# Causal linear attention with a top-2 mixture-of-experts feed-forward layer

A Trainium2 kernel in raw Bass, and a series of changes to it. Each change is traced through the code, then its result is given.

The kernel handles 2048 tokens as 16 chunks of 128, in groups of four. For each chunk the tensor engine projects into `qkv_ps`, the scalar engine fills `eqk`, `rqk` and `v1`, the vector engine forms the features in `qk`, and GpSimd forms the outer products in `kv` that the tensor engine prefix-sums and `attend` consumes. Routing picks two experts per token, GpSimd scatters the normalised rows to `zbuf`, and a pipelined `tiles` loop runs the expert matmuls over tiles of 128 rows. The expert outputs are placed in `both`, summed with the normalised rows and normalised again into `out`. Counted semaphores such as `act_in`, `phi_done` and `state_done` order the engines, and small rings of buffers are reused once the awaited counts show that their readers are finished.

## The inputs

The reference program's inputs, by name, type and shape:

~~~text
L0_attn_x: float32 [1, 2048, 128]
L0_attn_Wq: float32 [128, 128]
L0_attn_Wk: float32 [128, 128]
L0_attn_Wv: float32 [128, 128]
L0_attn_Wo: float32 [128, 128]
L0_ffn_router_scale: float32 [128]
L0_ffn_router_w: float32 [128, 8]
L0_ffn_gating_w: float32 [8, 2, 256, 128]
L0_ffn_linear_w: float32 [8, 256, 128]
L0_ffn_per_expert_scale: float32 [8]
~~~

## The kernel

This version passes the check below. Parts that the changes do not touch are left out, as marked.

~~~python
from contextlib import ExitStack
import concourse.bass as bass
from concourse import mybir
from concourse.alu_op_type import AluOpType as ALU
F32 = mybir.dt.float32
F32R = mybir.dt.float32r
BF16 = mybir.dt.bfloat16
I32 = mybir.dt.int32
U32 = mybir.dt.uint32
ACT = mybir.ActivationFunctionType
AX = mybir.AxisListType
P = 128
D = 128
T = 2048
CHUNKS = T // P
GROUP = 4
GROUPS = CHUNKS // GROUP
PAIR = 2
PAIRS = CHUNKS // PAIR
PE_PAIRS = (3, 5, 6, 7)
POOL_PAIRS = (1, 2, 4)
V_PAIR = PAIRS - 1
H, HD = 16, 8
HE = HD + 1
KV = H * HE * HD
HEADS = [(0, 6), (6, 12), (12, 16)]
E, K, HID = 8, 2, 256
HB = HID // P
REGION = T + P
SPARE = E * REGION
BUFS = 16
FULL = T * K // P
TILES = FULL + E - 1
QUOTA = [0]
# ... lines 35 to 37 left out
PHASES = len(QUOTA) - 1
MOST = max(b - a for a, b in zip(QUOTA, QUOTA[1:]))
CUM0 = 4
POW_AT, ROWS_AT = 0, 2
NSPARE = TILES - FULL
PADS = E + NSPARE
ROW = D + 2
LN_EPS, RMS_EPS, DEN_MIN = 1e-5, 1e-6, 1e-6
BELOW = -3.0e38
CONST = {}
# ... lines 48 to 52 left out
NCONST = _at
class Steps:
    def __init__(self, eng, sem):
        self.eng, self.sem, self.base, self.n = eng, sem, 0, 0
    def start(self, base):
        self.base, self.n = base, 0
    def ready(self, last=0):
        self.eng.wait_ge(self.sem, self.base + self.n - last)
    def did(self, ins):
        ins.then_inc(self.sem, 1)
        self.n += 1
    def chain(self, ins):
        self.did(ins)
        self.ready()
def build(nc, xT, x, wqkv, wo, rw, rscale, pes, gate_w, lin_w, consts, out):
    zbuf = nc.dram_tensor("zbuf", (SPARE + NSPARE * P, ROW), F32, kind="Internal").ap()
    both = nc.dram_tensor("both", (K * T + PADS * P, D), F32, kind="Internal").ap()
    with ExitStack() as ctx:
        def sb(name, shape, dt=F32):
            return ctx.enter_context(nc.sbuf_tensor(name, shape, dt))
        def bank(name, shape):
            return ctx.enter_context(nc.psum_tensor(name, shape, F32))
        def sem(name):
            return ctx.enter_context(nc.semaphore(name))
        C = sb("C", [P, NCONST])
        def const(name):
            a, b = CONST[name]
            return C[:, a:b]
# ... lines 81 to 120 left out
        R = {n: sb("r_" + n, [P, GROUP, E]) for n in ("eq1", "key1", "rest", "eq2", "key2")}
# ... lines 122 to 164 left out
        B = [bank(f"bank{i}", [P, 512]) for i in range(8)]
# ... lines 166 to 258 left out
        dve_steps = sem("dve_steps")
        def is_last(g):
            return isinstance(g, int) and g == GROUPS - 1
        def z_of(c):
            return rows[:, c, 0, 0:D]
        def total_of(g):
            c = slice(PAIR * g, PAIR * g + PAIR)
            return sum_ps[g].rearrange("p (c d) -> p c d", d=D) if g in PE_PAIRS else s2[:, c, :]
        def exists(g, m):
            return not isinstance(g, int) or 0 <= GROUP * g + m < CHUNKS
        def groups(eng, step, start=lambda g: None):
# ... lines 270 to 278 left out
        def at(k):
            return slice(k, k + 1) if isinstance(k, int) else bass.ds(k, 1)
        def after(eng, signal, count):
            if not (isinstance(count, int) and count <= 0):
                eng.wait_ge(signal, count)
        def yout_ps(k):
            return B[6 + (k % 2 if k >= QUOTA[-2] else 0)][:, 0:D]
        def rank_of(g):
            return last_rank_ps if g == GROUPS - 1 else rank_ps
        def tiles(eng, *stages, beside=lambda k: None):
            for k in range(TILES + max(lag for lag, _ in stages)):
                for lag, stage in stages:
                    if 0 <= k - lag < TILES:
                        stage(k - lag, (k - lag) % BUFS)
                beside(k)
        block = ctx.enter_context(nc.Block())
        @block.sync
        def _(sp):
# ... lines 297 to 305 left out
            def load(g):
                for j in range(GROUP):
                    n = GROUP * g + j
                    sp.wait_ge(qkv_done, n - GROUP + 1)
                    sp.dma_start(xTs[:, j, :], xT[:, bass.ds(n * P, P)]).then_inc(xT_loaded[j], 16)
# ... lines 311 to 319 left out
            def look_up(k):
                sp.reg_load(rows_at[k % 8], tile_r[0:1, k:k + 1])
            def fetch(k):
                b = k % BUFS
                at = sp.snap(rows_at[k % 8], min_val=0, max_val=SPARE + (NSPARE - 1) * P)
                if k >= BUFS:
                    sp.wait_ge(placed[b], 16 * (k // BUFS))
                sp.dma_start(zin[:, b, :], zbuf[bass.ds(at, P), :]).then_inc(zin_loaded[b], 16)
            def pad():
                sp.wait_ge(cnt_done, 1)
                sp.wait_ge(pads_done, 1)
                end = sp.alloc_register("rows_end")
                for e in range(E):
                    sp.reg_load(end, cnt_i[0:1, e:e + 1])
                    at = sp.snap(end, min_val=0, max_val=SPARE - P)
                    sp.dma_start(zbuf[bass.ds(at, P), :], pads[:, e, :]).then_inc(padded, 16)
                sp.dma_start(zbuf[SPARE:, :].rearrange("(b p) r -> p b r", p=P), pads[:, E:, :]).then_inc(padded, 16)
# ... lines 337 to 362 left out
            for g in range(PAIRS):
                if g == V_PAIR:
                    sp.wait_ge(res_v_done, PAIR)
                else:
                    sp.wait_ge(res_done, PAIR * (g + 1))
                sp.dma_start(out[g * PAIR * P:(g + 1) * PAIR * P, :].rearrange("(c p) d -> p c d", p=P),
                             res[:, g * PAIR:(g + 1) * PAIR, :]).then_inc(stored, 16)
            sp.wait_ge(stored, 16 * PAIRS)
        @block.gpsimd
        def _(pool):
            pool.dma_start(w_r0[:, :], rw).then_inc(wr0_loaded, 16)
            pool.memset(v1[:, :, :], 1.0).then_inc(pool_set_up, 1)
            pool.memset(pads[:, :, :], 0.0).then_inc(pool_set_up, 1)
            pool.wait_ge(c_loaded, 16)
            pool.wait_ge(pool_set_up, 2)
            pool.tensor_copy(pads[:, :, D + 1].bitcast(I32), const("pad"))\
                .then_inc(pads_done, 1)
            def outer(g, m):
                n, s = GROUP * g + m, m % GROUP
                pool.wait_ge(phi_done, n + 1)
                after(pool, pre_done, 3 * (n - GROUP + 1))
                a = v1[:, n % (2 * GROUP), :].rearrange("p (h e) -> p h e", e=HE).unsqueeze(3).to_broadcast([P, H, HE, HD])
                b = qk[:, s, D:2 * D].rearrange("p (h d) -> p h d", d=HD).unsqueeze(2).to_broadcast([P, H, HE, HD])
                pool.tensor_tensor(kv[:, s, :].rearrange("p (h e d) -> p h e d", e=HE, d=HD), a, b,
                                   ALU.mult).then_inc(kv_done, 1)
            def roots(g):
                pool.wait_ge(vare_done, g + 1)
                pool.tensor_tensor(root[:, g], vare[:, g],
                                   const("half").rearrange("p (k c) -> p k c", k=2), ALU.pow).then_inc(root_done, 1)
            def root_of_last(i):
                pool.wait_ge(vare_done, GROUPS + i)
                pool.tensor_tensor(root[:, GROUPS - 1, i], vare[:, GROUPS - 1, i], const("half")[:, 0:GROUP],
                                   ALU.pow).then_inc(root_done, 1)
            def scatter(g, part=range(GROUP)):
                pool.wait_ge(route_done, g + 1)
                for j in part:
                    for r in range(K):
                        pool.indirect_dma_start(
                            zbuf, bass.IndirectOffsetOnAxis(ap=slot[:, g, r, j:j + 1].bitcast(U32), axis=0),
                            rows[:, GROUP * g + j, r, :], None).then_inc(scattered[g], 16)
            def split_low(parts):
                for e in parts:
                    pool.wait_ge(w_hi_done, e + 1)
                    pool.tensor_tensor(w_lo[:, e, :], w_g[:, e, :], w_hi[:, e, :].bitcast(F32),
                                       ALU.subtract).then_inc(w_lo_done, 1)
            def step(g, m, route):
                low = GROUP * g + m - 4
                w_parts = range(2 * low, 2 * low + 2) if 0 <= low < E // 2 else ()
                if route == 0:
                    if g >= 2:
                        scatter(g - 2, (0,))
                    roots(g - 1)
                if exists(g, m + 2):
                    outer(g, m + 2)
                if w_parts:
                    split_low(w_parts)
                if route == 0 and g >= 2:
                    scatter(g - 2, (1,))
                if route == 2 and g >= 2:
                    scatter(g - 2, (2, 3))
            for m in range(-2, 2):
                step(0, m, None)
            for g in range(GROUPS):
                for m in range(2, 6):
                    step(g, m, m - 2 if g else None)
            last = GROUPS - 1
            root_of_last(0)
            scatter(last - 1, (0, 1))
            root_of_last(1)
            scatter(last - 1, (2, 3))
            def place(k):
                b = k % BUFS
                pool.wait_ge(yout_done, k + 1)
                pool.indirect_dma_start(
                    both, bass.IndirectOffsetOnAxis(ap=zin[:, b, D + 1:D + 2].bitcast(U32), axis=0),
                    yout[:, b, :], None).then_inc(placed[b], 16)
            for k in range(0, POW_AT):
                place(k)
            pool.wait_ge(dlog_done, GROUPS)
            pool.tensor_tensor(R1["elog"][:, :], const("euler"), R1["dlog"][:, :], ALU.pow).then_inc(elog_done, 1)
            for k in range(POW_AT, ROWS_AT):
                place(k)
# ... lines 445 to 447 left out
            def power(g):
                c = slice(PAIR * g, PAIR * g + PAIR)
                pool.wait_ge(fvar_done, g + 1)
                pool.tensor_tensor(frs[:, c], fvar[:, c], const("half")[:, 0:PAIR], ALU.pow).then_inc(frs_done, 1)
            def add(g):
                c = slice(PAIR * g, PAIR * g + PAIR)
                pool.wait_ge(pl_loaded[g], 16)
                pool.tensor_tensor(s1[:, c, :], pl[:, c, 0, :], pl[:, c, 1, :], ALU.add).then_inc(s1_done, 1)
            for g in range(PAIRS + 2):
                if g in POOL_PAIRS:
                    add(g)
                if g >= 2:
                    power(g - 2)
        @block.tensor
        def _(pe):
            def project(g, m):
                n = GROUP * g + m
                pe.wait_ge(xT_loaded[m % GROUP], 16 * (g + m // GROUP + 1))
                after(pe, act_in, 3 * n)
                pe.matmul(qkv_ps[:, 0:3 * D], xTs[:, m % GROUP, :], w_qkv[:, :], start=True, stop=True)\
                  .then_inc(qkv_done, 1)
            def prefix(g, m):
                n, s = GROUP * g + m, m % GROUP
                pe.wait_ge(phi_done, n + 1)
                after(pe, qT_done, n)
                pe.transpose(qT_ps, qk[:, s, 0:D], const("ident")).then_inc(qTp_done, 1)
                pe.wait_ge(kv_done, n + 1)
                for b, (h0, h1) in enumerate(HEADS):
                    after(pe, pre_used, 3 * (n - 1) + b + 1 if not isinstance(g, int) or n else 0)
                    c0, c1 = h0 * HE * HD, h1 * HE * HD
                    pe.matmul(pre_ps[b][:, 0:c1 - c0], const("tri"), kv[:, s, c0:c1], start=True, stop=True)\
                      .then_inc(pre_done, 1)
            def state(g, m):
                n, s = GROUP * g + m, m % GROUP
                pe.wait_ge(state_used, n + 1)
                pe.matmul(state_ps, qk[:, s, D:2 * D], v1[:, n % (2 * GROUP), :], start=False, stop=False,
                          skip_group_check=True).then_inc(state_done, 1)
            def inter(g, m):
                n = GROUP * g + m
                pe.wait_ge(qT_done, n + 1)
                after(pe, o_done, n)
                pe.matmul(inter_ps, qT[:, m % 2, :], state_m[:, m % 2, :], start=True, stop=True)\
                  .then_inc(inter_done, 1)
            def turn_o(g, m):
                n = GROUP * g + m
                pe.wait_ge(o_done, n + 1)
                after(pe, y_used, n)
                pe.transpose(oT_ps, o[:, m % 2, :], const("ident")).then_inc(oTp_done, 1)
            def put_out(g, m):
                n = GROUP * g + m
                pe.wait_ge(oT_done, n + 1)
                pe.matmul(y_ps, const("ident"), xs[:, at(n), :].rearrange("p c d -> p (c d)"),
                          start=True, stop=False)
                pe.matmul(y_ps, oT[:, m % 2, :], w_o[:, :], start=False, stop=True).then_inc(y_done, 1)
            def turn_z(g):
                pe.wait_ge(z_done, GROUP * g + GROUP)
                for i in range(GROUP):
                    t = pe.transpose(turn_ps[:, i * P:(i + 1) * P], z_of(GROUP * g + i), const("ident"))
                t.then_inc(zTp_done, 1)
            def logits(g):
                pe.wait_ge(zT_done, g + 1)
                for i in range(GROUP):
                    t = pe.matmul(lg_ps[:, E * i:E * i + E], zT[:, i, :], w_r[:, :], start=True, stop=True)
                t.then_inc(lg_done, 1)
            def turn_last_z():
                pe.wait_ge(z_done, CHUNKS - GROUP // 2)
                pe.wait_ge(v_z_done, GROUP // 2)
                for i in range(GROUP):
                    t = pe.transpose(last_turn_ps[:, i * P:(i + 1) * P], z_of(CHUNKS - GROUP + i), const("ident"))
                t.then_inc(zTp_done, 1)
            def last_logits():
                pe.wait_ge(zT_done, GROUPS)
                for i in range(GROUP):
                    t = pe.matmul(last_lg_ps[:, E * i:E * i + E], zT[:, i, :], w_r[:, :], start=True, stop=True)
                t.then_inc(lg_done, 1)
            def ranks(g):
                pe.wait_ge(ind_done, g + 1)
                if g:
                    pe.wait_ge(rank_used, g)
                to = rank_of(g)
                pe.matmul(to, const("ones")[0:1, :],
                          base[0:1, :].unsqueeze(1).to_broadcast([1, GROUP + 1, E]), start=True, stop=False)
                n = GROUP * E
                pe.matmul(to[:, 0:n], stri_b[:, :], ind[:, :], start=False, stop=False)
                for by in range(1, GROUP + 1):
                    mm = pe.matmul(to[:, by * E:], ones_b[:, :], ind[:, 0:n + E - by * E], start=False,
                                   stop=by == GROUP)
                mm.then_inc(rank_done, 1)
            def clear_state():
                pe.wait_ge(c_loaded, 16)
                pe.wait_ge(set_up, 1)
                pe.matmul(state_ps, zero[:, 0:P], zero[:, :], start=True, stop=False, skip_group_check=True)\
                  .then_inc(state_zero, 1)
            pe.wait_ge(w_loaded, 16)
            def step(g, m, route):
                if route == 2:
                    if exists(g, m - 1):
                        prefix(g, m - 1)
                    if exists(g, m + 3):
                        project(g, m + 3)
                    pe.wait_ge(qT_done, GROUP * g + m if exists(g, m - 1) else CHUNKS)
                    turn_z(g - 1)
                    state(g, m - 1)
# ... lines 551 to 586 left out
            def look_up(k):
                if k in QUOTA:
                    pe.wait_ge(table_done, QUOTA.index(k) + 1)
                pe.reg_load(expert[k % 4], tile_e[0:1, at(k)])
            def expert_of(k):
                return pe.snap(expert[k % 4], min_val=0, max_val=E - 1)
            def turn_in(k, b):
                pe.wait_ge(zin_loaded[b], 16 * (k // BUFS + 1))
                pe.transpose(zinT_ps[b % 2][:, 0:P], zin[:, b, 0:D], const("ident")).then_inc(zinTp_done, 1)
# ... lines 596 to 606 left out
            def output(k, b):
                e = expert_of(k)
                pe.wait_ge(actT_done, k + 1)
                if k == QUOTA[-2]:
                    pe.wait_ge(rank_used, GROUPS)
                after(pe, yout_done, k if k <= QUOTA[-2] else k - 1)
                for h in range(HB):
                    mm = pe.matmul(yout_ps(k), actT[:, b % 2, h, :],
                                   w_l[:, bass.ds(e * (HB * D) + h * D, D)], start=(h == 0), stop=(h == HB - 1))
                mm.then_inc(yp_done, 1)
            def turn_act(k, b):
                pe.wait_ge(act_done, k + 1)
                for h in range(HB):
                    mm = pe.transpose(actT_ps[b % 2][:, h * P:(h + 1) * P], act[:, b % 2, h * P:(h + 1) * P],
                                      const("ident"))
                mm.then_inc(actTp_done, 1)
            def beside(k):
                if k == 1:
                    turn_last_z()
                if k == 2:
                    last_logits()
                if k == 4:
                    ranks(last)
            pe.wait_ge(w_lo_done, E)
            pe.wait_ge(wl_loaded, 16)
            pe.wait_ge(act_in, 3 * CHUNKS)
            pe.wait_ge(rank_used, last)
            look_up(0)
            tiles(pe, (0, turn_in), (1, gates), (3, output), (2, turn_act), beside=beside)
            pe.wait_ge(yout_done, TILES)
            for g in PE_PAIRS:
                c = slice(PAIR * g, PAIR * g + PAIR)
                pe.matmul(sum_ps[g], const("ident"), z_of(c),
                          start=True, stop=False)
            for g in PE_PAIRS:
                c = slice(PAIR * g, PAIR * g + PAIR)
                pe.wait_ge(pl_loaded[g], 16)
                pe.matmul(sum_ps[g], const("ident"), pl[:, c, 0, :], start=False, stop=False)
                pe.matmul(sum_ps[g], const("ident"), pl[:, c, 1, :], start=False, stop=True).then_inc(sum_done, 1)
        @block.scalar
        def _(ac):
            def inputs(g, m):
                n = GROUP * g + m
                ac.wait_ge(qkv_done, n + 1)
                after(ac, phi_done, n - 1)
                ac.activation(eqk[:, m % 2, :], qkv_ps[:, 0:2 * D], ACT.Exp).then_inc(act_in, 1)
                ac.activation(rqk[:, m % 2, :], qkv_ps[:, 0:2 * D], ACT.Relu).then_inc(act_in, 1)
                after(ac, state_done, n - 2 * GROUP + 1)
                after(ac, kv_done, n - 2 * GROUP + 1)
                ac.activation(v1[:, n % (2 * GROUP), :].rearrange("p (h e) -> p h e", e=HE)[:, :, 0:HD],
                              qkv_ps[:, 2 * D:3 * D].rearrange("p (h d) -> p h d", d=HD),
                              ACT.Copy).then_inc(act_in, 1)
            def copy_qT(g, m):
                n = GROUP * g + m
                ac.wait_ge(qTp_done, n + 1)
                after(ac, inter_done, n - 1)
                ac.copy(qT[:, m % 2, :], qT_ps).then_inc(qT_done, 1)
            def copy_oT(g, m):
                n = GROUP * g + m
                ac.wait_ge(oTp_done, n + 1)
                after(ac, y_done, n - 1)
                ac.copy(oT[:, m % 2, :], oT_ps).then_inc(oT_done, 1)
            def copy_y(g, m):
                n = GROUP * g + m
                ac.wait_ge(y_done, n + 1)
                after(ac, z_done, n - 2 * GROUP + 1)
                ac.activation(y[:, n % (2 * GROUP), :], y_ps, ACT.Identity,
                              accum_out=ysum[:, n:n + 1]).then_inc(y_used, 1)
            def spread(g, chunks=range(GROUP)):
                ac.wait_ge(negm_done, g + 2 if is_last(g) and GROUP - 1 in chunks else g + 1)
                for c in range(GROUP * g + chunks[0], GROUP * g + chunks[-1] + 1):
                    after(ac, ssq_done, c)
                    ac.activation(junk[:, :], y[:, c % (2 * GROUP), :], ACT.Square, bias=negm[:, c:c + 1],
                                  accum_out=ssq[:, c:c + 1]).then_inc(ssq_done, 1)
            def normalise(g, chunks=range(GROUP)):
                ac.wait_ge(shift_done, g + 1)
                ac.wait_ge(root_done, g + 1)
                for i in chunks:
                    c = GROUP * g + i
                    ac.activation(rows[:, c, :, 0:D],
                                  y[:, c % (2 * GROUP), :].unsqueeze(1).to_broadcast([P, K, D]), ACT.Identity,
                                  bias=shift[:, c:c + 1], scale=root[:, g, 0, i:i + 1]).then_inc(z_done, 1)
            def copy_zT(g):
                ac.wait_ge(zTp_done, g + 1)
                ac.copy(zT[:, :, :].rearrange("p c t -> p (c t)"), turn_ps[:, :]).then_inc(zT_done, 1)
            def copy_last_zT():
                ac.wait_ge(zTp_done, GROUPS)
                ac.copy(zT[:, :, :].rearrange("p c t -> p (c t)"), last_turn_ps).then_inc(zT_done, 1)
            def copy_logits(g):
                ac.wait_ge(lg_done, g + 1)
                ac.copy(lgs[:, :, :].rearrange("p c e -> p (c e)"), last_lg_ps if is_last(g) else lg_ps)\
                  .then_inc(lgs_done, 1)
            def exp_logits(g):
                ac.wait_ge(dlog_done, g + 1)
                ac.activation(R1["elog"][:, :], R1["dlog"][:, :], ACT.Exp).then_inc(elog_done, 1)
            def split_weights(i):
                ac.wait_ge(wg_loaded[i], 16)
                for e in range(i * E // GROUP, (i + 1) * E // GROUP):
                    ac.copy(w_hi[:, e, :], w_g[:, e, :]).then_inc(w_hi_done, 1)
# ... lines 706 to 750 left out
            def split_zin(k, b):
                ac.wait_ge(zinTp_done, k + 1)
                ac.copy(zin_hi[:, b % 2, :], zinT_ps[b % 2][:, 0:P]).then_inc(zin_hi_done, 1)
            def gelu_gate(k, b):
                ac.wait_ge(gate_done, k + 1)
                ac.activation(gelu[:, b % 2, :], gate_ps[b % 2][:, 0:HID], ACT.Gelu_apprx_tanh).then_inc(gelu_done, 1)
            def copy_actT(k, b):
                ac.wait_ge(actTp_done, k + 1)
                ac.copy(actT[:, b % 2, :, :].rearrange("p h t -> p (h t)"), actT_ps[b % 2][:, 0:HID])\
                  .then_inc(actT_done, 1)
            def beside(k):
                if k == 0:
                    ac.preload_act_table_set("gelu_apprx_tanh_and_others")
                    normalise(last, ahead)
                if k == 1:
                    copy_last_zT()
                if k == 2:
                    copy_logits(last)
            tiles(ac, (0, split_zin), (1, gelu_gate), (2, copy_actT), beside=beside)
            for g in range(V_PAIR):
                ac.wait_ge(fshift_done, g + 1)
                ac.wait_ge(frs_done, g + 1)
                for j in range(PAIR):
                    i = PAIR * g + j
                    ac.activation(res[:, i, :], total_of(g)[:, j, :], ACT.Identity, bias=fshift[:, i:i + 1],
                                  scale=frs[:, i:i + 1]).then_inc(res_done, 1)
        @block.vector
        def _(ve):
            st = Steps(ve, dve_steps)
            for c in cum:
                st.did(ve.memset(c[:, :], 0.0))
            st.did(ve.memset(done_rows[:, :, :], 0.0))
            ve.memset(zero[:, :], 0.0).then_inc(set_up, 1)
            ve.wait_ge(c_loaded, 16)
            ve.tensor_copy(stri_b[:, :], const("stri")).then_inc(set_up, 1)
            ve.tensor_copy(ones_b[:, :], const("ones")).then_inc(set_up, 1)
            ve.tensor_copy(rows[:, :, :, D + 1].bitcast(I32),
                           const("tok").rearrange("p (c r) -> p c r", r=K)).then_inc(set_up, 1)
            ve.wait_ge(wr_loaded, 32)
            ve.wait_ge(wr0_loaded, 16)
            ve.wait_ge(rs_loaded, 16)
            ve.tensor_scalar(w_r[:, :], w_r0[:, :], w_rs[:, 0:1], None, ALU.mult).then_inc(set_up, 1)
            st.chain(ve.tensor_copy(base[:, :], const("ebase")))
            def heads(t, n=H):
                return t.rearrange("p (h e) -> p h e", e=HE)
            def features(g, m):
                n, s = GROUP * g + m, m % GROUP
                ve.wait_ge(act_in, 3 * (n + 1))
                after(ve, state_done, n - GROUP + 1)
                after(ve, kv_done, n - GROUP + 1)
                ve.scalar_tensor_tensor(out=qk[:, s, :], in0=eqk[:, m % 2, :], scalar=1.0, in1=rqk[:, m % 2, :],
                                        op0=ALU.min, op1=ALU.add).then_inc(phi_done, 1)
            def mask_state(g, m):
                n = GROUP * g + m
                if isinstance(g, int) and n < 1:
                    ve.wait_ge(state_zero, 1)
                else:
                    ve.wait_ge(state_done, n)
                after(ve, inter_done, n - 1)
                ve.tensor_tensor(state_m[:, m % 2, :], state_ps, const("block"), ALU.mult).then_inc(state_used, 1)
            def attend(g, m, between):
                n, s = GROUP * g + m, m % GROUP
                q = qk[:, s, 0:D].rearrange("p (h d) -> p h d", d=HD)
                if exists(g, m + 3):
                    features(g, m + 3)
                for b, (h0, h1) in enumerate(HEADS):
                    ve.wait_ge(pre_done, 3 * n + b + 1)
                    if b == 0:
                        after(ve, summed, n)
                    nh = h1 - h0
                    cols = nh * HE * HD
                    ve.tensor_tensor(
                        prod[:, h0 * HE * HD:h1 * HE * HD].rearrange("p (h e d) -> p h e d", e=HE, d=HD),
                        pre_ps[b][:, 0:cols].rearrange("p (h e d) -> p h e d", e=HE, d=HD),
                        q[:, h0:h1, :].unsqueeze(2).to_broadcast([P, nh, HE, HD]), ALU.mult).then_inc(pre_used, 1)
                    between(b)
                ve.wait_ge(pre_used, 3 * (n + 1))
                after(ve, inter_used, n)
                ve.tensor_reduce(num[:, :], prod[:, :].rearrange("p (c d) -> p c d", d=HD), AX.X,
                                 ALU.add).then_inc(summed, 1)
                between(3)
                if exists(g, m + 1):
                    mask_state(g, m + 1)
                between(4)
                ve.wait_ge(inter_done, n + 1)
                ve.wait_ge(summed, n + 1)
                after(ve, o_done, n)
                ve.tensor_tensor(inter_ps, inter_ps, num[:, :], ALU.add).then_inc(inter_used, 1)
                between(5)
                ve.wait_ge(inter_used, n + 1)
                ve.tensor_scalar(den[:, :], heads(inter_ps)[:, :, HD], DEN_MIN, None, ALU.max).then_inc(den_done, 1)
                between(6)
                ve.wait_ge(den_done, n + 1)
                ve.reciprocal(rden[:, :], den[:, :]).then_inc(rden_done, 1)
                between(7)
                ve.wait_ge(rden_done, n + 1)
                after(ve, oTp_done, n - 1)
                ve.tensor_tensor(o[:, m % 2, :].rearrange("p (h d) -> p h d", d=HD), heads(inter_ps)[:, :, 0:HD],
                                 rden[:, :].unsqueeze(2).to_broadcast([P, H, HD]), ALU.mult).then_inc(o_done, 1)
                between(8)
            def by_token(t):
                return t.unsqueeze(2).to_broadcast([P, GROUP, E])
            def by_rank(t):
                return t.unsqueeze(1).to_broadcast([P, K, GROUP, E])
            def tt(out, a, b, op, last=0):
                st.ready(last)
                st.did(ve.tensor_tensor(out, a, b, op))
            def ts(out, a, s1, s2, op0, op1=None, last=0):
                st.ready(last)
                st.did(ve.tensor_scalar(out, a, s1, s2, op0) if op1 is None else
                       ve.tensor_scalar(out, a, s1, s2, op0, op1))
            def reduce(out, a, op, last=0):
                st.ready(last)
                st.did(ve.tensor_reduce(out, a, AX.X, op))
            def inverse(out, a, last=0):
                st.ready(last)
                st.did(ve.reciprocal(out, a))
            def copy(out, a, last=0):
                st.ready(last)
                st.did(ve.tensor_copy(out, a))
            desc = const("desc").rearrange("p (c e) -> p c e", e=E)
            A = {n: t[:, :, :] for n, t in R.items()} | {n: t[:, :] for n, t in R1.items()}
            def cols(g):
                return slice(GROUP * g, GROUP * g + GROUP)
            def mean(g, a, b):
                ve.wait_ge(y_used, GROUP * g + b)
                c = slice(GROUP * g + a, GROUP * g + b)
                ve.tensor_scalar(negm[:, c], ysum[:, c], -1.0 / D, None, ALU.mult).then_inc(negm_done, 1)
            def mean_and_variance(g, i):
                if i == 1:
                    mean(g, 0, GROUP)
                if i == 4:
                    ve.wait_ge(ssq_done, GROUP * g + GROUP)
                    if is_last(g):
                        ve.tensor_scalar(vare[:, g, 0], ssq[:, cols(g)], 1.0 / D, LN_EPS, ALU.mult, ALU.add)\
                          .then_inc(vare_done, 1)
                    else:
                        ts(vare[:, g, 0], ssq[:, cols(g)], 1.0 / D, LN_EPS, ALU.mult, ALU.add)
                if i == 5:
                    if is_last(g):
                        ve.wait_ge(vare_done, GROUPS)
                    inverse(vrec[:, :], vare[:, g, 0])
                if i == 6:
                    tt(vrel[:, :], ssq[:, cols(g)], vrec[:, :], ALU.mult)
                if i == 7:
                    st.ready()
                    ve.tensor_scalar(vare[:, g, 1], vrel[:, :], D * RMS_EPS, None, ALU.add)\
                      .then_inc(vare_done, 1)
            def shifts_of(g):
                ve.wait_ge(root_done, g + 1)
                ve.wait_ge(negm_done, g + 2 if is_last(g) else g + 1)
                ve.tensor_tensor(shift[:, cols(g)], negm[:, cols(g)], root[:, g, 0], ALU.mult)\
                  .then_inc(shift_done, 1)
            def choose(g, i):
                logit = lgs[:, :, :]
                if i == 3:
                    ve.wait_ge(lgs_done, g + 1)
                    reduce(A["m1"], logit, ALU.max)
                if i == 4:
                    tt(A["eq1"], logit, by_token(A["m1"]), ALU.is_equal)
                    tt(A["key1"], A["eq1"], desc, ALU.mult)
                if i == 5:
                    reduce(A["k1"], A["key1"], ALU.max)
                    tt(A["ind1"], desc, by_token(A["k1"]), ALU.is_equal)
                if i == 6:
                    st.ready()
                    st.did(ve.scalar_tensor_tensor(out=A["rest"], in0=A["ind1"], scalar=BELOW, in1=logit,
                                                   op0=ALU.mult, op1=ALU.add))
                    reduce(A["m2"], A["rest"], ALU.max)
                if i == 7:
                    tt(A["eq2"], A["rest"], by_token(A["m2"]), ALU.is_equal)
                    tt(A["key2"], A["eq2"], desc, ALU.mult)
                if i == 8:
                    reduce(A["k2"], A["key2"], ALU.max)
# ... lines 925 to 927 left out
                    ve.tensor_tensor(ind[:, :].rearrange("p (c e) -> p c e", e=E), A["ind1"], A["ind2"],
                                     ALU.add).then_inc(ind_done, 1)
                    st.ready()
                    if is_last(g):
                        ve.wait_ge(root_done, GROUPS + 1)
                    ve.tensor_tensor(A["dlog"], A["gap"], root[:, g, 1], ALU.mult).then_inc(dlog_done, 1)
            def weigh_and_place(g, i):
                if i == 2:
# ... lines 936 to 940 left out
                    st.ready()
                    ve.tensor_copy((base2 if is_last(g) else base)[:, :], rank_of(g)[:, GROUP * E:]).then_inc(rank_used, 1)
                if i == 3:
                    ve.wait_ge(elog_done, g + 1)
# ... lines 945 to 958 left out
            def normalise_behind():
                g = GROUPS - 1
                ve.wait_ge(shift_done, GROUPS)
                for i in behind:
                    c = GROUP * g + i
# ... lines 964 to 967 left out
            def centre(g, i):
                if i == 3:
                    shifts_of(g)
            def table(p, i):
# ... lines 972 to 995 left out
                if i == 3:
                    tt(past[:, 0:n, :], top[0:1, :].unsqueeze(1).to_broadcast([1, n, E]),
                       num_t.unsqueeze(2).to_broadcast([1, n, E]), ALU.is_le)
                    ts(mcum[:, :], cum[3][:, CUM0 - 1:], float(n), None, ALU.min, last=1)
                if i == 4:
                    tt(pskip[:, 0:n, :], past[:, 0:n, :], skip[0:1, :].unsqueeze(1).to_broadcast([1, n, E]),
                       ALU.mult, last=1)
                    tt(taken[:, :], mcum[:, 1:], mcum[:, 0:E], ALU.subtract, last=1)
                    reduce(te_f[:, 0:n], past[:, 0:n, :], ALU.add, last=2)
                if i == 5:
                    reduce(tr_f[:, 0:n], pskip[:, 0:n, :], ALU.add, last=2)
                    ts(tile_e[:, mine], te_f[:, 0:n], float(E - 1), None, ALU.min, last=1)
                    st.ready(2)
                    st.did(ve.scalar_tensor_tensor(out=done_rows[:, p + 1, 0:E], in0=taken[:, :], scalar=float(P),
                                                   in1=done_rows[:, p, 0:E], op0=ALU.mult, op1=ALU.add))
                    st.ready(1)
                    ve.scalar_tensor_tensor(out=tile_r[:, mine], in0=num_r, scalar=done_rows[0:1, p, 0:1],
                                            in1=tr_f[:, 0:n], op0=ALU.add, op1=ALU.add).then_inc(table_done, 1)
            parts = (mean_and_variance, centre, choose, weigh_and_place)
            def step(g, m, route):
                def between(i):
                    if route == 2 and i == 5 and is_last(g):
                        mean(g, 0, GROUP - 1)
                    if route is not None:
                        parts[route](g - 1, i)
                    if route == 1 and is_last(g) and i >= 3:
                        table(0, i - 3)
                if exists(g, m - 1):
                    attend(g, m - 1, between)
                else:
                    if exists(g, m + 2):
                        features(g, m + 2)
                    if isinstance(g, int) and g == 0 and m == 0:
                        mask_state(0, 0)
                    for i in range(9):
                        between(i)
                        if route == 3 and i == 5:
                            mean(g, GROUP - 1, GROUP)
                    if route == 3:
                        mean_and_variance(g, 4)
            groups(ve, step)
            last = GROUPS - 1
            def beside(k):
                if k == 0:
                    for i in (5, 6, 7):
                        mean_and_variance(last, i)
                    shifts_of(last)
# ... lines 1043 to 1055 left out
                if k == 5:
                    for i in (4, 5, 6, 7):
                        weigh_and_place(last, i)
                    ve.wait_ge(rank_used, GROUPS)
                    ve.tensor_copy(cnt_i[:, :], base2[:, :]).then_inc(cnt_done, 1)
                if 6 <= k < 9:
                    table(2, 2 * k - 12)
                    table(2, 2 * k - 11)
            def rest_zin(k, b):
                ve.wait_ge(zin_hi_done, k + 1)
                ve.tensor_tensor(zin_lo[:, b % 2, :], zinT_ps[b % 2][:, 0:P], zin_hi[:, b % 2, :].bitcast(F32),
                                 ALU.subtract).then_inc(zin_lo_done, 1)
            def activate(k, b):
                ve.wait_ge(gelu_done, k + 1)
                ve.scalar_tensor_tensor(out=act[:, b % 2, :], in0=gelu[:, b % 2, :], scalar=zin[:, b, D:D + 1],
                                        in1=gate_ps[b % 2][:, HID:2 * HID], op0=ALU.mult, op1=ALU.mult)\
                  .then_inc(act_done, 1)
            def take(k, b):
                ve.wait_ge(yp_done, k + 1)
                ve.tensor_copy(yout[:, b, :], yout_ps(k)).then_inc(yout_done, 1)
            tiles(ve, (0, rest_zin), (3, take), (1, activate), beside=beside)
            ve.wait_ge(v_z_done, GROUP // 2)
            ve.wait_ge(z_done, CHUNKS - GROUP // 2)
            def total(g):
                c = slice(PAIR * g, PAIR * g + PAIR)
                if g in POOL_PAIRS:
                    ve.wait_ge(s1_done, POOL_PAIRS.index(g) + 1)
                else:
                    ve.wait_ge(pl_loaded[g], 16)
                    ve.tensor_tensor(s1[:, c, :], pl[:, c, 0, :], pl[:, c, 1, :], ALU.add).then_inc(s1v_done, 1)
                    ve.wait_ge(s1v_done, sum(h not in PE_PAIRS + POOL_PAIRS for h in range(g + 1)))
                ve.tensor_tensor(s2[:, c, :], s1[:, c, :], z_of(c), ALU.add).then_inc(s2_done, 1)
            def statistics(g):
                if g in PE_PAIRS:
                    ve.wait_ge(sum_done, PE_PAIRS.index(g) + 1)
                else:
                    ve.wait_ge(s2_done, sum(h not in PE_PAIRS for h in range(g + 1)))
                for j in range(PAIR):
                    ve.bn_stats(fstat[:, PAIR * g + j, :], total_of(g)[:, j, :]).then_inc(fstat_done, 1)
            def aggregate(g):
                ve.wait_ge(fstat_done, PAIR * (g + 1))
                for i in range(PAIR * g, PAIR * g + PAIR):
                    ve.bn_aggr(fmv[:, i, :], fstat[:, i, :]).then_inc(fmv_done, 1)
            def variances(g):
                c = slice(PAIR * g, PAIR * g + PAIR)
                ve.wait_ge(fmv_done, PAIR * (g + 1))
                ve.tensor_scalar(fvar[:, c], fmv[:, c, 1], LN_EPS, None, ALU.add).then_inc(fvar_done, 1)
            def shifts(g):
                c = slice(PAIR * g, PAIR * g + PAIR)
                ve.wait_ge(frs_done, g + 1)
                ve.scalar_tensor_tensor(out=fshift[:, c], in0=fmv[:, c, 0], scalar=-1.0, in1=frs[:, c],
                                        op0=ALU.mult, op1=ALU.mult).then_inc(fshift_done, 1)
            for g in range(PAIRS + 2):
                if g < PAIRS and g not in PE_PAIRS:
# ... lines 1110 to 1119 left out
            for j in range(PAIR):
                i = PAIR * V_PAIR + j
                ve.tensor_scalar(res[:, i, :], total_of(V_PAIR)[:, j, :], frs[:, i:i + 1], fshift[:, i:i + 1],
                                 ALU.mult, ALU.add).then_inc(res_v_done, 1)
def constants():
    import numpy as np
    c = np.zeros((P, NCONST), np.float32)
    i = np.arange(P)
    def put(name, v):
        a, b = CONST[name]
        c[:, a:b] = v
# ... lines 1131 to 1135 left out
    put("desc", np.tile(E - np.arange(E), GROUP)[None, :])
# ... lines 1137 to 1144 left out
def kernel(**inputs):
# ... lines 1146 to 1165 left out
    args = [nc.dram_tensor("in_" + k, v.shape, F32, kind="ExternalInput").ap() for k, v in arrays.items()]
    out = nc.dram_tensor("out_0", (T, D), F32, kind="ExternalOutput").ap()
# ... lines 1168 to 1171 left out
~~~

## The check

Each version is built for the chip and then run in the instruction-level simulator with its race detector on. The run must end, and the outputs must be finite and agree with the reference within bounds. A version can fail by a data race (a PSUM bank conflict among them), a semaphore race, a deadlock, NaN or inf, wrong values, a read of memory that it has not written, or a refusal by the build. The simulator fills memory that was never written with NaN and refuses most reads of bytes that still belong to an earlier tile.

## Change 1, to the kernel above

~~~diff
--- before.py
+++ after.py
@@ -377,6 +377,13 @@
             pool.wait_ge(pool_set_up, 2)
             pool.tensor_copy(pads[:, :, D + 1].bitcast(I32), const("pad"))\
                 .then_inc(pads_done, 1)
+            def features(g, m):
+                n, s = GROUP * g + m, m % GROUP
+                pool.wait_ge(act_in, 4 * (n + 1))
+                after(pool, state_done, n - GROUP + 1)
+                after(pool, kv_done, n - GROUP + 1)
+                after(pool, pre_used, 3 * (n - GROUP + 1))
+                pool.tensor_tensor(qk[:, s, :], eqk[:, m % 2, :], rqk[:, m % 2, :], ALU.add).then_inc(phi_done, 1)
             def outer(g, m):
                 n, s = GROUP * g + m, m % GROUP
                 pool.wait_ge(phi_done, n + 1)
@@ -413,6 +420,7 @@
                         scatter(g - 2, (0,))
                     roots(g - 1)
                 if exists(g, m + 2):
+                    features(g, m + 2)
                     outer(g, m + 2)
                 if w_parts:
                     split_low(w_parts)
@@ -463,7 +471,7 @@
             def project(g, m):
                 n = GROUP * g + m
                 pe.wait_ge(xT_loaded[m % GROUP], 16 * (g + m // GROUP + 1))
-                after(pe, act_in, 3 * n)
+                after(pe, act_in, 4 * n - 1)
                 pe.matmul(qkv_ps[:, 0:3 * D], xTs[:, m % GROUP, :], w_qkv[:, :], start=True, stop=True)\
                   .then_inc(qkv_done, 1)
             def prefix(g, m):
@@ -629,7 +637,7 @@
                     ranks(last)
             pe.wait_ge(w_lo_done, E)
             pe.wait_ge(wl_loaded, 16)
-            pe.wait_ge(act_in, 3 * CHUNKS)
+            pe.wait_ge(act_in, 4 * CHUNKS)
             pe.wait_ge(rank_used, last)
             look_up(0)
             tiles(pe, (0, turn_in), (1, gates), (3, output), (2, turn_act), beside=beside)
@@ -649,13 +657,15 @@
                 n = GROUP * g + m
                 ac.wait_ge(qkv_done, n + 1)
                 after(ac, phi_done, n - 1)
-                ac.activation(eqk[:, m % 2, :], qkv_ps[:, 0:2 * D], ACT.Exp).then_inc(act_in, 1)
+                ac.activation(eqk[:, m % 2, :], qkv_ps[:, 0:2 * D], ACT.Relu, scale=-1.0).then_inc(act_in, 1)
                 ac.activation(rqk[:, m % 2, :], qkv_ps[:, 0:2 * D], ACT.Relu).then_inc(act_in, 1)
                 after(ac, state_done, n - 2 * GROUP + 1)
                 after(ac, kv_done, n - 2 * GROUP + 1)
                 ac.activation(v1[:, n % (2 * GROUP), :].rearrange("p (h e) -> p h e", e=HE)[:, :, 0:HD],
                               qkv_ps[:, 2 * D:3 * D].rearrange("p (h d) -> p h d", d=HD),
                               ACT.Copy).then_inc(act_in, 1)
+                ac.wait_ge(act_in, 4 * n + 1)
+                ac.activation(eqk[:, m % 2, :], eqk[:, m % 2, :], ACT.Exp, scale=-1.0).then_inc(act_in, 1)
             def copy_qT(g, m):
                 n = GROUP * g + m
                 ac.wait_ge(qTp_done, n + 1)
@@ -793,13 +803,6 @@
             st.chain(ve.tensor_copy(base[:, :], const("ebase")))
             def heads(t, n=H):
                 return t.rearrange("p (h e) -> p h e", e=HE)
-            def features(g, m):
-                n, s = GROUP * g + m, m % GROUP
-                ve.wait_ge(act_in, 3 * (n + 1))
-                after(ve, state_done, n - GROUP + 1)
-                after(ve, kv_done, n - GROUP + 1)
-                ve.scalar_tensor_tensor(out=qk[:, s, :], in0=eqk[:, m % 2, :], scalar=1.0, in1=rqk[:, m % 2, :],
-                                        op0=ALU.min, op1=ALU.add).then_inc(phi_done, 1)
             def mask_state(g, m):
                 n = GROUP * g + m
                 if isinstance(g, int) and n < 1:
@@ -811,8 +814,6 @@
             def attend(g, m, between):
                 n, s = GROUP * g + m, m % GROUP
                 q = qk[:, s, 0:D].rearrange("p (h d) -> p h d", d=HD)
-                if exists(g, m + 3):
-                    features(g, m + 3)
                 for b, (h0, h1) in enumerate(HEADS):
                     ve.wait_ge(pre_done, 3 * n + b + 1)
                     if b == 0:
@@ -1023,8 +1024,6 @@
                 if exists(g, m - 1):
                     attend(g, m - 1, between)
                 else:
-                    if exists(g, m + 2):
-                        features(g, m + 2)
                     if isinstance(g, int) and g == 0 and m == 0:
                         mask_state(0, 0)
                     for i in range(9):
~~~

The change moves `features` from the vector engine to GpSimd as a plain add, has the scalar engine build its exponential operand in `eqk` with a Relu and an in-place Exp, and raises the `act_in` counts to four per chunk. Two things are to be checked: whether `project` overwrites `qkv_ps` only after its three reads, and whether GpSimd rewrites a `qk` slot only after every reader has finished.

`inputs` raises `act_in` four times per chunk: Relu at scale -1.0 into `eqk`, Relu into `rqk`, the Copy into `v1`, the in-place Exp. Only the first three read `qkv_ps`. The third increment of chunk n - 1 is number 4(n - 1) + 3 = 4n - 1, the count in `after(pe, act_in, 4 * n - 1)`. The Trainium skill (PSUM — Partial Sum Buffer) states that ScalarE's queue is strict FIFO and that matmuls complete in program order, so all three reads are done at that count.

Slot `m % GROUP` of `qk` last served chunk n - 4. Its readers are `outer`, the `state` matmul, the three products of `attend` and the transpose in `prefix`. `features` awaits `kv_done` and `state_done` at n - 3 and `pre_used` at 3(n - 3), which covers the first three. The transpose precedes the `pre_done` matmuls that `attend` awaits, so it is finished too.

Exp at scale -1.0 of max(-x, 0) is exp(min(x, 0)), which equals the former min(exp(x), 1).

Verdict: it passes the check.

Result: the version passed the check.

## Change 2, on top of change 1

~~~diff
--- before.py
+++ after.py
@@ -471,7 +471,7 @@
             def project(g, m):
                 n = GROUP * g + m
                 pe.wait_ge(xT_loaded[m % GROUP], 16 * (g + m // GROUP + 1))
-                after(pe, act_in, 4 * n - 1)
+                after(pe, act_in, 3 * n)
                 pe.matmul(qkv_ps[:, 0:3 * D], xTs[:, m % GROUP, :], w_qkv[:, :], start=True, stop=True)\
                   .then_inc(qkv_done, 1)
             def prefix(g, m):
~~~

The change lowers the `act_in` count that `project` awaits before its matmul into `qkv_ps` from `4 * n - 1` to `3 * n`. Two things are to be checked: whether that wait, for every chunk, covers all three scalar-engine reads of the previous chunk's `qkv_ps`, and whether the tensor engine's other waits before `project` order those reads ahead of the matmul wherever this wait does not.

`inputs` raises `act_in` four times per chunk, and the first three of its activations read `qkv_ps`. The last of those reads for chunk n - 1, the Copy into `v1`, carries increment 4(n - 1) + 3 = 4n - 1. The new wait is for 3n. At n = 1 both numbers are 3. At n = 2 the wait is for 6, which is the Relu into `rqk` of chunk 1, while the Copy is number 7. The wait leaves that read uncovered, and the gap grows with n.

The `xT_loaded` wait is for an input transfer, and the printed `load` awaits only `qkv_done`, by a formula that gives -1 for chunk 2. In the printed branch of `step`, `prefix(g, m - 1)` precedes `project(g, m + 3)`, so its `phi_done` wait concerns a chunk four behind; for chunk 2 there is none.

So the matmul of chunk 2 may write `qkv_ps` while the Copy of chunk 1 still reads it. The Trainium skill (PSUM — Partial Sum Buffer) calls a tensor-engine write beside a ScalarE read of one bank and quadrant a collision. This is a data race.

Verdict: it fails with a data race.

Result: the version failed with a data race.

~~~text
PsumBankConflict: PSUM bank conflict (core 0): PE WRITE(bank0) and the earlier Activation READ(bank0) both use PSUM bank 0, partitions 0-31, and nothing orders them: the earlier instruction is Activation instruction #7 and engine PE is only synchronized with Activation instructions through #6. Two engines may not access one 2048-byte PSUM bank within the same 32-partition quadrant at the same time, reads included and whether or not their bytes overlap (here partitions 0-127 on Activation and 0-127 on PE): the bank is one single-ported RAM per partition and the hardware does not arbitrate. On trn2 the NEFF runs to completion and NRT reports TRAINIUM_NC_ERROR_TYPE_PSUM_COLLISION (NRT_EXEC_COMPLETED_WITH_ERR, code 1004), a colliding read can return corrupted data and a colliding Activation or DVE write is mostly dropped; measured for every pairing of a PE write, an Activation read or write and a DVE read or write in one block, clean across quadrants and across banks. Order the two with a semaphore wait, or put them on different banks. (neuron-cc's scheduler fences such pairs, in a pass concourse does not run; Tile serializes the accesses to each PSUM bank.)
[cut]
~~~

## Change 3, on top of change 1

~~~diff
--- before.py
+++ after.py
@@ -803,6 +803,13 @@
             st.chain(ve.tensor_copy(base[:, :], const("ebase")))
             def heads(t, n=H):
                 return t.rearrange("p (h e) -> p h e", e=HE)
+            def features(g, m):
+                n, s = GROUP * g + m, m % GROUP
+                ve.wait_ge(act_in, 3 * (n + 1))
+                after(ve, state_done, n - GROUP + 1)
+                after(ve, kv_done, n - GROUP + 1)
+                ve.scalar_tensor_tensor(out=qk[:, s, :], in0=eqk[:, m % 2, :], scalar=1.0, in1=rqk[:, m % 2, :],
+                                        op0=ALU.min, op1=ALU.add).then_inc(phi_done, 1)
             def mask_state(g, m):
                 n = GROUP * g + m
                 if isinstance(g, int) and n < 1:
@@ -814,6 +821,8 @@
             def attend(g, m, between):
                 n, s = GROUP * g + m, m % GROUP
                 q = qk[:, s, 0:D].rearrange("p (h d) -> p h d", d=HD)
+                if exists(g, m + 3):
+                    features(g, m + 3)
                 for b, (h0, h1) in enumerate(HEADS):
                     ve.wait_ge(pre_done, 3 * n + b + 1)
                     if b == 0:
@@ -882,14 +891,8 @@
                     mean(g, 0, GROUP)
                 if i == 4:
                     ve.wait_ge(ssq_done, GROUP * g + GROUP)
-                    if is_last(g):
-                        ve.tensor_scalar(vare[:, g, 0], ssq[:, cols(g)], 1.0 / D, LN_EPS, ALU.mult, ALU.add)\
-                          .then_inc(vare_done, 1)
-                    else:
-                        ts(vare[:, g, 0], ssq[:, cols(g)], 1.0 / D, LN_EPS, ALU.mult, ALU.add)
+                    ts(vare[:, g, 0], ssq[:, cols(g)], 1.0 / D, LN_EPS, ALU.mult, ALU.add)
                 if i == 5:
-                    if is_last(g):
-                        ve.wait_ge(vare_done, GROUPS)
                     inverse(vrec[:, :], vare[:, g, 0])
                 if i == 6:
                     tt(vrel[:, :], ssq[:, cols(g)], vrec[:, :], ALU.mult)
~~~

The change puts a vector-engine `features` back into `attend` beside the GpSimd one, and computes the last group's `vare[:, g, 0]` through `ts`, dropping its `vare_done` increment and wait. Two things are to be checked: whether `vare_done` reaches every count that `root_of_last` awaits, and whether each `qk` slot is written, and `phi_done` raised, once per chunk in an order its readers can rely on.

`GROUPS` is 4. In `mean_and_variance`, `i == 7` raises `vare_done` once per group, which makes 4, and the removed line at `i == 4` gave the fifth. `root_of_last(i)` awaits `GROUPS + i`, so 4 and then 5. The printed increments now stop at 4, and `root_of_last(1)` could never pass. That fault stands after every group's steps on GpSimd, so the one below is met first.

GpSimd's `features` raises `phi_done` once per chunk, and `outer` for chunk 1 awaits 2, meaning chunks 0 and 1. `attend` for chunk 0 now opens with the vector engine's `features` for chunk 3, which raises the same semaphore. Its one effective wait is `act_in` at 12, the last increment of chunk 2, and `inputs` for chunk 2 awaits `phi_done` only at 1.

No printed wait therefore places this increment after the wait of `outer` for chunk 1. The count of 2 can be chunk 0 plus this one, and no longer means that slot 1 of `qk` is written. Slot 3 also has two writers. The wait is a semaphore race.

Verdict: it fails with a semaphore race.

Result: the version failed with a semaphore race.

~~~text
SemaphoreRace: DVE (I-3587) increments semaphore 118:phi_done from 2 to 3 and is not ordered after Pool (I-557)'s wait for it >= 2, which can be met by Pool (I-555) (incremented it to 2) and also by this update: on hardware the wait may pass after either.
~~~

## Change 4, on top of change 1

~~~diff
--- before.py
+++ after.py
@@ -379,7 +379,7 @@
                 .then_inc(pads_done, 1)
             def features(g, m):
                 n, s = GROUP * g + m, m % GROUP
-                pool.wait_ge(act_in, 4 * (n + 1))
+                pool.wait_ge(act_in, 3 * (n + 1))
                 after(pool, state_done, n - GROUP + 1)
                 after(pool, kv_done, n - GROUP + 1)
                 after(pool, pre_used, 3 * (n - GROUP + 1))
~~~

The change lowers the `act_in` count that the GpSimd `features` awaits before reading `eqk` and `rqk` from `4 * (n + 1)` to `3 * (n + 1)`. Two things are to be checked: whether the in-place Exp on chunk n's `eqk` has finished before `features` reads it, and whether chunk n's `rqk` has been written before that read for every n.

For chunk n the scalar engine's increments of `act_in` are 4n + 1 (Relu at scale -1.0 into `eqk`), 4n + 2 (Relu into `rqk`), 4n + 3 (the Copy into `v1`) and 4n + 4 (the in-place Exp on `eqk`). `features` on GpSimd now awaits 3n + 3. For chunk 0 that is 3, the Copy, while the Exp is number 4. The other waits in `features` have counts of -3 and -9 there, and `after` skips them. So the add for chunk 0 may read `eqk` while the Exp is still to write it.

The write of `rqk` is number 4n + 2, which 3n + 3 covers only for n = 0 and n = 1. At n = 2 the wait is for 9 and the write is number 10. At n = 3 the wait is for 12, which is the last increment of chunk 2. This second fault begins two chunks later than the first.

The first read to go wrong is therefore that of `eqk` in chunk 0: nothing orders GpSimd's add after the scalar engine's Exp. This is a data race.

Verdict: it fails with a data race.

Result: the version failed with a data race.

~~~text
RaceCondition: Single-core race (core 0)
READ(eqk) without proper synchronization with prior op WRITE(eqk) which is Activation instruction #4, but this READ is only synchronized with Activation instructions through #3.
Prior Instruction I-2957 : ACT Activation wait:S[act_in]>=1 out=[dt.float32@eqk_set:[[512, 128], [1, 256]]] in=[dt.float32@eqk_set:[[512, 128], [1, 256]], 0, -1, 0] func=ActivationFunctionType.Exp  update:S[act_in]++1
Current Instruction I-551 :  PL TensorTensor wait:S[act_in]>=3 out=[dt.float32@qk_set:[[1024, 128], [1, 256]]] in=[dt.float32@eqk_set:[[512, 128], [1, 256]], dt.float32@rqk_set:[[512, 128], [1, 256]]] op=AluOpType.add  update:S[phi_done]++1
~~~

## Change 5, on top of change 1

~~~diff
--- before.py
+++ after.py
@@ -637,7 +637,7 @@
                     ranks(last)
             pe.wait_ge(w_lo_done, E)
             pe.wait_ge(wl_loaded, 16)
-            pe.wait_ge(act_in, 4 * CHUNKS)
+            pe.wait_ge(act_in, 3 * CHUNKS)
             pe.wait_ge(rank_used, last)
             look_up(0)
             tiles(pe, (0, turn_in), (1, gates), (3, output), (2, turn_act), beside=beside)
~~~

The change lowers the `act_in` count that the tensor engine awaits before the expert `tiles` loop from `4 * CHUNKS` to `3 * CHUNKS`. Two things are to be checked: whether every scalar-engine read of `qkv_ps` is finished before the loop's matmuls and transposes write any bank it shares, and whether the `phi_done` wait in `prefix` for the last chunk follows all of that chunk's `act_in` increments.

`inputs` raises `act_in` 4 times for each of 16 chunks, 64 in all. The new wait for `3 * CHUNKS` is for 48, which is the last increment of chunk 11. Taken alone it says nothing of the `qkv_ps` reads of chunks 12 to 15. The order of those reads before the loop has to come from a wait the tensor engine has already passed.

`prefix` runs for chunk 15 inside `step`, which the tensor engine works through before `tiles`. It starts with `pe.wait_ge(phi_done, n + 1)`, a wait for 16. Only GpSimd's `features` raises `phi_done`, once per chunk, so the sixteenth increment is that of chunk 15. Before its add, that call awaits `act_in` at `4 * (n + 1)`, which is 64, the total of all increments.

At 64 every activation of `inputs` for every chunk is complete, the three reads of `qkv_ps` and the Exp included. The tensor engine therefore reaches the loop with all 48 reads behind it, whichever bank the loop writes. The lowered count removes no order that the kernel depends on.

Verdict: it passes the check.

Result: the version passed the check.

## Change 6, on top of change 1

~~~diff
--- before.py
+++ after.py
@@ -657,7 +657,7 @@
                 n = GROUP * g + m
                 ac.wait_ge(qkv_done, n + 1)
                 after(ac, phi_done, n - 1)
-                ac.activation(eqk[:, m % 2, :], qkv_ps[:, 0:2 * D], ACT.Relu, scale=-1.0).then_inc(act_in, 1)
+                ac.activation(eqk[:, m % 2, :], qkv_ps[:, 0:2 * D], ACT.Exp).then_inc(act_in, 1)
                 ac.activation(rqk[:, m % 2, :], qkv_ps[:, 0:2 * D], ACT.Relu).then_inc(act_in, 1)
                 after(ac, state_done, n - 2 * GROUP + 1)
                 after(ac, kv_done, n - 2 * GROUP + 1)
~~~

The change makes the first activation in `inputs` write `eqk` with Exp of `qkv_ps` in place of Relu at scale -1.0, leaving the later in-place Exp as it is. Two things are to be checked: whether `eqk` holds the exponential of min(x, 0) when `features` adds `rqk`, and whether the `act_in` wait of `4 * n + 1` orders the first write of `eqk` before the in-place read.

The first activation of `inputs` now writes exp(x) into `eqk`. The last one, `ac.activation(eqk[:, m % 2, :], eqk[:, m % 2, :], ACT.Exp, scale=-1.0)`, still runs on the same slot and turns it into exp(-exp(x)). `features` then does a plain add of `rqk`, which is max(x, 0). At x = 0 the sum is exp(-1), about 0.37, where exp(min(x, 0)) + max(x, 0) is 1. For very negative x it tends to 1 where it should tend to 0. At x = 2 it is about 2.0 where it should be 3. `eqk` does not hold the exponential of min(x, 0).

The first write is increment 4n + 1 of `act_in`, and `ac.wait_ge(act_in, 4 * n + 1)` stands before the in-place activation. ScalarE's queue is a strict FIFO, so that count is this write, and the order holds. No count changes either, since each chunk still brings four increments.

The kernel thus runs to its end without a race. Both halves of `qk` carry a wrong feature map into every attention sum, so the output values are wrong.

Verdict: it gives wrong values.

Result: the version gave wrong values.

~~~text
output 0 (1, 2048, 128): relative error 1.658e-01 (under 2e-2 is asked for); farthest at (0, 956, 34): 2.9623255729675293 for -1.7114545106887817
~~~

## Change 7, on top of change 1

~~~diff
--- before.py
+++ after.py
@@ -664,8 +664,6 @@
                 ac.activation(v1[:, n % (2 * GROUP), :].rearrange("p (h e) -> p h e", e=HE)[:, :, 0:HD],
                               qkv_ps[:, 2 * D:3 * D].rearrange("p (h d) -> p h d", d=HD),
                               ACT.Copy).then_inc(act_in, 1)
-                ac.wait_ge(act_in, 4 * n + 1)
-                ac.activation(eqk[:, m % 2, :], eqk[:, m % 2, :], ACT.Exp, scale=-1.0).then_inc(act_in, 1)
             def copy_qT(g, m):
                 n = GROUP * g + m
                 ac.wait_ge(qTp_done, n + 1)
~~~

The change removes from `inputs` the wait on `act_in` and the in-place Exp on `eqk` that follows it. Two things are to be checked: whether `eqk` holds the exponential of min(x, 0) when `features` adds it to `rqk`, and whether the increments left on `act_in` reach every count awaited by `features`, by `project` and by the tensor engine ahead of `tiles`.

With the last activation gone, `eqk` keeps what Relu at scale -1.0 wrote, max(-x, 0). Adding `rqk`, max(x, 0), gives |x| in `qk`, and not exp(min(x, 0)) + max(x, 0). That is a fault of values, and it would show only in a run that ends.

`act_in` now rises by three per chunk. `project` for chunk 0 awaits no count of `act_in`, and `inputs` for chunk 0 brings the count to 3. `project` for chunk 1 awaits 4 - 1 = 3 and passes, and `inputs` for chunk 1 brings 6. GpSimd's `features` passes chunk 0 at 4 and then stands at 8 for chunk 1.

`project` for chunk 2 awaits 8 - 1 = 7, with `act_in` at 6. The seventh increment belongs to the first activation of `inputs` for chunk 2, which stands behind `ac.wait_ge(qkv_done, n + 1)`, a wait for 3. `qkv_done` is 2, and its third increment comes from the matmul that `project` is holding back. Each engine waits for the other, and the kernel deadlocks. The later count of 64 ahead of `tiles` is out of reach as well, against a total of 48.

Verdict: it deadlocks.

Result: the version deadlocked.

~~~text
DeadlockException: Deadlock detected!
simulate(): machine quiescent with 21 timeline(s) still parked — deadlock:
  core 0 I-2961: parked on SemWait { wait: SyncWait { sync_type: semaphore, id: 116, ant_name: Some("qkv_done"), wait_mode: sem_ge_imm, wait_value: Some(3), wait_reg: None }, receive_overhead_ns: 4 }
  core 0 I-3553: parked on SemWait { wait: SyncWait { sync_type: semaphore, id: 115, ant_name: Some("state_zero"), wait_mode: sem_ge_imm, wait_value: Some(1), wait_reg: None }, receive_overhead_ns: 7 }
  core 0 I-3555: parked on DeviceAcquire { device: Engine { engine: DVE, component: WAIT_STAGE }, role: OTHER, parts: DeviceParts { mask: 65535, mode: 0 } }
  core 0 I-3557: parked on DeviceAcquire { device: Engine { engine: DVE, component: WAIT_STAGE }, role: OTHER, parts: DeviceParts { mask: 65535, mode: 0 } }
[cut]
~~~
